# Transformer stack: self- and cross-attention, gated experts, routers, layer norms

A Trainium2 kernel in raw Bass, and a series of changes to it. Each change is traced through the code, then its result is given.

The kernel keeps activations transposed in SBUF, with features on 128 partitions in `KD` = 2 blocks and T = 2048 tokens along the free dimension, and runs layer norms, attentions, routers and expert layers in turn. Inside each layer the tensor engine fills PSUM banks of `m.ps`, the vector and scalar engines evacuate them, and the sync engine moves weights and results. In `cross_attention`, scores pass through a maximum, a subtract, an exponential, a transpose, a value matmul, a normalisation and a transpose back, with two-slot buffers indexed by `n % 2` or `i % 2`. In `self_attention`, scores use banks 2 to 5 and values accumulate in bank 6, which is copied to `o` and stored to DRAM for the final division. Counting semaphores order all of this; early `sem_inc` calls give credits, so that a wait for a free slot passes on the first trips.

## The inputs

The reference program's inputs, by name, type and shape:

~~~text
x: float32 [2, 1024, 256]
ctx_1024: float32 [2, 77, 256]
mask_1x1xSxS2_ik0: int32 [1, 1, 1024, 77]
mask_BxS2_ik0: int32 [2, 77]
L0_xattn_qkv_w: float32 [768, 256]
L0_xattn_qkv_b: float32 [768]
L0_xattn_sa_out_w: float32 [256, 256]
L0_xattn_sa_out_b: float32 [256]
L0_xattn_in_proj_w: float32 [768, 256]
L0_xattn_in_proj_b: float32 [768]
L0_xattn_mha_out_w: float32 [256, 256]
L0_xattn_mha_out_b: float32 [256]
L0_xattn_lin1_w: float32 [1024, 256]
L0_xattn_lin1_b: float32 [1024]
L0_xattn_lin2_w: float32 [256, 1024]
L0_xattn_lin2_b: float32 [256]
L0_xattn_ln1_g: float32 [256]
L0_xattn_ln1_b: float32 [256]
L0_xattn_ln2_g: float32 [256]
L0_xattn_ln2_b: float32 [256]
L0_xattn_ln3_g: float32 [256]
L0_xattn_ln3_b: float32 [256]
L0_ffn_ln_g: float32 [256]
L0_ffn_ln_b: float32 [256]
L0_ffn_wq: float32 [256, 256]
L0_ffn_wk: float32 [256, 256]
L0_ffn_wv: float32 [256, 256]
L0_ffn_wo: float32 [256, 256]
L0_ffn_gate_w: float32 [8, 256]
L0_ffn_w1: float32 [8, 256, 1024]
L0_ffn_b1: float32 [8, 1024]
L0_ffn_w2: float32 [8, 1024, 256]
L0_ffn_b2: float32 [8, 256]
L1_xattn_wq: float32 [256, 256]
L1_xattn_bq: float32 [256]
L1_xattn_wk: float32 [256, 256]
L1_xattn_bk: float32 [256]
L1_xattn_wv: float32 [256, 256]
L1_xattn_bv: float32 [256]
L1_xattn_wo: float32 [256, 256]
L1_xattn_bo: float32 [256]
L1_ffn_router_w: float32 [256, 8]
L1_ffn_up_w: float32 [8, 256, 1024]
L1_ffn_down_w: float32 [8, 1024, 256]
L2_xattn_wq: float32 [256, 256]
L2_xattn_wk: float32 [256, 256]
L2_xattn_wv: float32 [256, 256]
L2_xattn_wo: float32 [256, 256]
L2_xattn_rel_bias: float32 [32, 16]
L2_ffn_rw1: float32 [256, 256]
L2_ffn_rb1: float32 [256]
L2_ffn_rw2: float32 [256, 8]
L2_ffn_rb2: float32 [8]
L2_ffn_we1: float32 [8, 256, 1024]
L2_ffn_be1: float32 [8, 1024]
L2_ffn_we2: float32 [8, 1024, 256]
L2_ffn_be2: float32 [8, 256]
L3_xattn_Wq: float32 [256, 256]
L3_xattn_bq: float32 [256]
L3_xattn_Wk: float32 [256, 256]
L3_xattn_bk: float32 [256]
L3_xattn_Wv: float32 [256, 256]
L3_xattn_bv: float32 [256]
L3_xattn_Wp: float32 [256, 256]
L3_xattn_bp: float32 [256]
L3_ffn_w1: float32 [256, 1024]
L3_ffn_b1: float32 [1024]
L3_ffn_w2: float32 [1024, 256]
L3_ffn_b2: float32 [256]
~~~

## The kernel

This version passes the check below. Parts that the changes do not touch are left out, as marked.

~~~python
from contextlib import ExitStack, contextmanager
import numpy as np
import concourse.bass as bass
from concourse import mybir
F32 = mybir.dt.float32
F32R = mybir.dt.float32r
I32 = mybir.dt.int32
ALU = mybir.AluOpType
ACT = mybir.ActivationFunctionType
AX = mybir.AxisListType.X
P = 128
B, S, D = 2, 1024, 256
T = B * S
KD = D // P
CH = 512
NC = T // CH
S2 = 77
FF = 1024
NF = FF // P
E = 8
EPS = 1e-5
MAGIC = 1.5 * 2.0 ** 23
FIX = 256.0
BIG = 1e30
NT = S // P
BUCKETS = 32
OFFS = S + S2 - 1
SH = 32
SD = D // SH
HG = 4
NG = SH // HG
NKC = S // P
VECS = [
# ... lines 34 to 40 left out
VEC_AT = {}
for _name, _k in VECS:
    VEC_AT[_name] = sum(k for nm, k in VECS[:len(VEC_AT)])
NVEC = sum(k for _, k in VECS)
@contextmanager
def phase(nc, names):
    with ExitStack() as ctx:
        sems = [ctx.enter_context(nc.semaphore(name)) for name in names]
        yield sems
        with nc.Block() as block:
            @block.gpsimd
            def _(pool):
                for s in sems:
                    pool.sem_clear(s)
# ... lines 55 to 60 left out
def wait_apart(m, eng, sem, value):
    eng.wait_ge(sem, value)
    eng.sem_inc(m.passed, 1)
# ... lines 64 to 67 left out
        def _(pe):
            for c, cc in chunks(pe):
                pe.wait_ge(centred, c + 1)
                for k in range(KD):
                    mm = pe.matmul(m.ps[:, cc, :], m.mean_w[:, :], src[:, k, tok(c)], start=k == 0, stop=k == KD - 1)
                mm.then_inc(mean, 1)
            for c, cc in chunks(pe):
                pe.wait_ge(squared, c + 1)
                pe.wait_ge(root, c + 1)
                for k in range(KD):
                    mm = pe.matmul(m.ps[:, 2 + cc, :], m.mean_w[:, :], m.sq[:, cc, k, :], start=k == 0, stop=k == KD - 1)
                mm.then_inc(var, 1)
        @block.vector
        def _(dve):
            dve.sem_inc(centred, 2)
            for c, cc in chunks(dve):
                dve.wait_ge(mean, c + 1)
                for k in range(KD):
                    ins = dve.tensor_tensor(dst[:, k, tok(c)], src[:, k, tok(c)], m.ps[:, cc, :], ALU.subtract)
                ins.then_inc(centred, 1)
            for c, cc in chunks(dve):
                dve.wait_ge(root, 2 + c + 1)
                dve.wait_ge(scaled, c + 1)
                dve.reciprocal(m.rs[:, cc, :], m.std[:, tok(c)]).then_inc(recip, 1)
            if gain:
                for c, cc in chunks(dve):
                    dve.wait_ge(scaled, 2 + c + 1)
                    dve.tensor_scalar(dst[:, 0, tok(c)], dst[:, 0, tok(c)], m.col(gain, 0), m.col(shift, 0), ALU.mult, ALU.add)
                    dve.tensor_scalar(dst[:, 1, tok(c)], dst[:, 1, tok(c)], m.col(gain, 1), m.col(shift, 1), ALU.mult, ALU.add)
        @block.scalar
        def _(act):
            act.sem_inc(root, 2)
            for c, cc in chunks(act):
                act.wait_ge(centred, 2 + c + 1)
                wait_apart(m, act, var, c + 1)
                act.activation(m.sq[:, cc, :, :], dst[:, :, tok(c)], ACT.Square).then_inc(squared, 1)
            for c, cc in chunks(act):
                wait_apart(m, act, var, 2 + c + 1)
                act.activation(m.std[:, tok(c)], m.ps[:, 2 + cc, :], ACT.Sqrt, bias=m.eps[:, 0:1]).then_inc(root, 1)
        @block.gpsimd
        def _(pool):
            pool.sem_inc(var, 2)
            pool.sem_inc(scaled, 2)
            for c, cc in chunks(pool):
                wait_apart(m, pool, recip, c + 1)
                for k in range(KD):
                    ins = pool.tensor_tensor(dst[:, k, tok(c)], dst[:, k, tok(c)], m.rs[:, cc, :], ALU.mult)
                ins.then_inc(scaled, 1)
def load_weights(nc, m, slots):
    with phase(nc, ["weights_in"]) as (loaded,), nc.Block() as block:
        @block.sync
        def _(sp):
            for slot, w in slots:
                sp.dma_start(m.wp[:, slot], w.rearrange("(k p) n -> p k n", p=P)).then_inc(loaded, 16)
            sp.wait_ge(loaded, 16 * len(slots))
# ... lines 123 to 125 left out
        def _(pe):
            for c, cc in chunks(pe):
                for j in range(KD):
                    pe.wait_ge(evac, 2 * c + j + 1)
                    for k in range(KD):
                        mm = pe.matmul(m.ps[:, 2 * cc + j, :], m.wp[:, slot, k, j * P:(j + 1) * P], src[:, k, tok(c)],
                                       start=k == 0, stop=k == KD - 1)
                    mm.then_inc(full, 1)
        if plus is None:
            @block.scalar
            def _(act):
                act.sem_inc(evac, 4)
                for c, cc in chunks(act):
                    for j in range(KD):
                        wait_apart(m, act, full, 2 * c + j + 1)
                        act.activation(dst[:, j, tok(c)], m.ps[:, 2 * cc + j, :], func,
                                       bias=m.col(bias, j) if bias else 0.0).then_inc(evac, 1)
        else:
            @block.vector
            def _(dve):
                dve.sem_inc(evac, 4)
                for c, cc in chunks(dve):
                    for j in range(KD):
                        dve.wait_ge(full, 2 * c + j + 1)
                        dve.scalar_tensor_tensor(out=dst[:, j, tok(c)], in0=m.ps[:, 2 * cc + j, :],
                                                 scalar=m.col(bias, j) if bias else 0.0,
                                                 in1=plus[:, j, tok(c)], op0=ALU.add, op1=ALU.add).then_inc(evac, 1)
def add(nc, m, name, dst, src):
    with nc.Block() as block:
        @block.vector
        def _(dve):
            for c, cc in chunks(dve):
                dve.tensor_tensor(dst[:, :, tok(c)], dst[:, :, tok(c)], src[:, :, tok(c)], ALU.add)
def cross_attention(nc, m, name, src, dst, heads, adjust, scale, bq, bk, bv_row, io):
# ... lines 160 to 164 left out
    NU = NT * nr
    names = ["in", "kv_full", "kv_evac", "ones_col", "diag", "q_full", "q_evac", "s_full", "adj1", "adjusted",
             "s_max", "s_sub", "exp", "t_full", "floor", "t_evac", "o_full", "o_rec", "o_norm", "oT_full", "oT_evac",
             "adj_in", "adj_out", "tb_full", "tb_evac", "tb_out", "bias_in0", "bias_in1"]
    with ExitStack() as ctx:
        sems = ctx.enter_context(phase(nc, [f"{name}_{s}" for s in names]))
        (loaded, kv_full, kv_evac, ones_col, diag, q_full, q_evac, s_full, adj1, adjusted, s_max, s_sub, exp_done,
         t_full, floor, t_evac, o_full, o_rec, o_norm, oT_full, oT_evac, adj_in, adj_out, tb_full, tb_evac, tb_out,
         bias_in0, bias_in1) = sems
        bias_in = [bias_in0, bias_in1]
        def sb(nm, shape, dt=F32):
            return ctx.enter_context(nc.sbuf_tensor(f"{name}_{nm}", shape, dt))
# ... lines 177 to 181 left out
        bv = sb("bv", [1, D])
        one = sb("one", [1, S2])
        qT = sb("qT", [P, KD, S])
        sc = sb("sc", [P, 2, hv, S2])
        pr = sb("pr", [P, 2, hv, S2])
        prT = sb("prT", [S2, 2, hv, P])
        mx = sb("mx", [P, 2, hv])
        rec = sb("rec", [P, heads])
        on = sb("on", [P, 2, D])
        if adjust == "replace":
            mask_i = sb("mask_i", [P, NT, S2], I32)
            keep = sb("keep", [P, NT, S2])
            low = sb("low", [P, NT, S2])
        if adjust == "keep":
            mask_i = sb("mask_i", [P, B, S2], I32)
# ... lines 197 to 200 left out
        if adjust == "bias":
# ... lines 202 to 205 left out
            by_off_d = nc.dram_tensor("bias_by_offset", (heads, OFFS), F32).ap()
# ... lines 207 to 214 left out
        def _(sp):
# ... lines 216 to 222 left out
            if adjust == "keep":
                for b in range(B):
                    sp.dma_start(mask_i[:, b, :], io["mask_b"][b:b + 1, :].broadcast_to([P, S2])).then_inc(loaded, 16)
                sp.dma_start(mask_c[:, :], io["mask_bT"]).then_inc(loaded, 16)
            if adjust == "bias":
# ... lines 228 to 238 left out
        def _(pe):
# ... lines 240 to 260 left out
            with pe.Fori(0, B) as b:
# ... lines 262 to 268 left out
                def scores_of(n):
# ... lines 270 to 272 left out
                    for j in range(nj):
                        fb, h = (hv * r + 4 * j) // hb, (hv * r + 4 * j) % hb
                        mm = pe.matmul(m.ps[:, 2 * (n % 2) + j, 0:4 * S2], qT[:, fb, i * P:(i + 1) * P],
                                       k_diag[:, bass.ds(b, 1), fb, h:h + 4, :].rearrange("p a h s -> p (a h s)"),
                                       start=True, stop=True)
                    mm.then_inc(s_full, 1)
                def turn(n):
                    pe.wait_ge(exp_done, b * NU + n + 3)
                    pe.wait_ge(t_evac, b * NU + n + 1)
                    for hh in range(hv):
                        mm = pe.transpose(m.ps[0:S2, 4 + hh // 4, (hh % 4) * P:(hh % 4 + 1) * P], pr[:, n % 2, hh, :], m.ident[:, :])
                    mm.then_inc(t_full, 1)
                def values(n):
                    i, r = n // nr, n % nr
                    pe.wait_ge(t_evac, b * NU + n + 2)
                    if r == 0:
                        pe.wait_ge(o_norm, b * NT + i + 1)
                    for hh in range(hv):
                        h = hv * r + hh
                        mm = pe.matmul(m.ps[:, 6, h * (d + 1):(h + 1) * (d + 1)], prT[:, n % 2, hh, :],
                                       val[:, bass.ds(b, 1), h, :].rearrange("p a e -> p (a e)"), start=True, stop=True)
                    mm.then_inc(o_full, 1)
                def back(i):
                    pe.wait_ge(o_norm, b * NT + i + 2)
                    pe.wait_ge(oT_evac, b * NT + i + 1)
                    for k in range(KD):
                        mm = pe.transpose(m.ps[:, 7, k * P:(k + 1) * P], on[:, i % 2, k * P:(k + 1) * P], m.ident[:, :])
                    mm.then_inc(oT_full, 1)
                pe.wait_ge(q_evac, b * 4 + 4)
                scores_of(0)
                scores_of(1)
                for n in range(NU + 3):
                    if n + 2 < NU:
# ... lines 306 to 313 left out
        def _(act):
            act.sem_inc(t_evac, 1)
            act.sem_inc(oT_evac, 1)
            act.sem_inc(exp_done, 2)
            for j in range(KD):
                act.wait_ge(kv_full, j + 1)
# ... lines 320 to 334 left out
            with act.Fori(0, B) as b:
# ... lines 336 to 345 left out
                for n in range(NU + 3):
# ... lines 347 to 349 left out
                        act.wait_ge(t_full, b * NU + n + 3)
                        act.wait_ge(o_full, b * NU + n + 1)
                        act.activation(prT[:, n % 2].rearrange("s (c h) q -> s c h q", c=2),
                                       m.ps[0:S2, 4:6, :].rearrange("s c (h q) -> s c h q", q=P), ACT.Copy).then_inc(t_evac, 1)
                    if n >= 3 and (n - 3) % nr == nr - 1:
                        i = (n - 3) // nr
                        wait_apart(m, act, oT_full, b * NT + i + 3)
                        act.activation(dst[:, :, bass.ds(b * S + i * P, P)],
                                       m.ps[:, 7, 0:D].rearrange("p (k q) -> p k q", k=KD), ACT.Copy).then_inc(oT_evac, 1)
        @block.gpsimd
        def _(pool):
            pool.sem_inc(o_full, 2)
            pool.sem_inc(t_full, 2)
            pool.sem_inc(oT_full, 2)
        @block.vector
        def _(dve):
            dve.sem_inc(s_read, 2)
            dve.sem_inc(o_norm, 1)
            dve.wait_ge(loaded, 16 * n_in)
            if adjust == "keep":
# ... lines 370 to 373 left out
                for b in range(B):
                    ins = dve.tensor_copy(val[:, b, :, d:d + 1].rearrange("s h a -> s (h a)"),
                                          keep_c[:, b:b + 1].broadcast_to([S2, heads]))
                ins.then_inc(ones_col, 1)
                dve.wait_ge(adj1, 3)
# ... lines 379 to 386 left out
            for b in range(B):
                for k in range(KD):
                    dve.tensor_tensor(k_diag[:, b, k], kT[:, k, b * S2:(b + 1) * S2].unsqueeze(1).broadcast_to([P, hb, S2]),
                                      rows[:, :].unsqueeze(2).broadcast_to([P, hb, S2]), ALU.mult).then_inc(diag, 1)
            with dve.Fori(0, B) as b:
                def soft(n):
                    i, r = n // nr, n % nr
                    at = b * NU + n + 1
                    s3, s4 = sc[:, n % 2], by_bank(sc[:, n % 2])
                    dve.wait_ge(s_full, at)
                    dve.wait_ge(exp_done, at)
                    source = m.ps[:, 2 * (n % 2):2 * (n % 2) + nj, 0:4 * S2].rearrange("p j (h s) -> p j h s", s=S2)
                    if adjust == "replace":
                        k4 = keep[:, i:i + 1, :].unsqueeze(1).broadcast_to([P, nj, 4, S2])
                        l3 = low[:, i:i + 1, :].broadcast_to([P, hv, S2])
                        dve.tensor_tensor(s4, source, k4, ALU.mult).then_inc(adj_out, 1)
                        dve.wait_ge(adj_out, at + 2)
                        dve.tensor_tensor(s3, s3, l3, ALU.add).then_inc(adjusted, 1)
                    if adjust == "keep":
                        l4 = low[:, bass.ds(b, 1), :].unsqueeze(1).broadcast_to([P, nj, 4, S2])
                        dve.tensor_tensor(s4, source, l4, ALU.add).then_inc(adjusted, 1)
                    if adjust == "bias":
                        dve.wait_ge(bias_in[i % 2], b * (8 * NT) + 16 * (i // 2 + 1))
                        dve.tensor_tensor(s4, source, by_bank(bias_t[:, i % 2, hv * r:hv * (r + 1)]), ALU.add).then_inc(adjusted, 1)
                    if adjust:
                        dve.wait_ge(adjusted, at + credit(adjusted))
                        source = s4
                    dve.tensor_reduce(mx[:, n % 2, :].rearrange("p (j h) -> p j h", j=nj), source, AX, ALU.max).then_inc(s_max, 1)
                    dve.wait_ge(s_max, at)
                    dve.tensor_tensor(s4, source, mx[:, n % 2, :].rearrange("p (j h) -> p j h", j=nj).unsqueeze(3).broadcast_to([P, nj, 4, S2]),
                                      ALU.subtract).then_inc(s_sub, 1)
                def norm(i):
                    o = m.ps[:, 6, 0:heads * (d + 1)].rearrange("p (h e) -> p h e", e=d + 1)
                    dve.wait_ge(o_full, b * NU + (i + 1) * nr + 2)
                    if adjust == "keep":
                        dve.tensor_scalar(rec[:, :].unsqueeze(2), o[:, :, d:d + 1], 1e-30, None, ALU.max).then_inc(floor, 1)
                        dve.wait_ge(floor, b * NT + i + 1)
                        dve.reciprocal(rec[:, :], rec[:, :]).then_inc(o_rec, 1)
                    else:
                        dve.reciprocal(rec[:, :].unsqueeze(2), o[:, :, d:d + 1]).then_inc(o_rec, 1)
                    dve.wait_ge(o_rec, b * NT + i + 1)
                    dve.wait_ge(oT_full, b * NT + i + 1)
                    dve.tensor_tensor(on[:, i % 2, :].rearrange("p (h e) -> p h e", e=d), o[:, :, 0:d],
                                      rec[:, :].unsqueeze(2).broadcast_to([P, heads, d]), ALU.mult).then_inc(o_norm, 1)
                for n in range(NU + 2):
                    if n < NU:
                        soft(n)
                    if n >= 2 and (n - 2) % nr == nr - 1:
                        norm((n - 2) // nr)
def experts(nc, m, name, src, dst, n_exp, func, w1_d, w2_d, b1, b2, mode, gates_d=None):
# ... lines 437 to 439 left out
    RING = 4
    LAG = 2
    names = ["w1_in", "w2_in", "w_high", "w1_split", "w2_split", "gate_in0", "gate_in1", "src_high", "src_split", "h_full", "h_raw", "h_high",
             "h_split", "y_step", "y_evac", "y_tmp"]
    with ExitStack() as ctx:
# ... lines 445 to 448 left out
        def sb(nm, shape, dt=F32):
            return ctx.enter_context(nc.sbuf_tensor(f"{name}_{nm}", shape, dt))
# ... lines 451 to 477 left out
        TURN = 2 if n_exp == 1 else 2 * per_chunks
        @block.sync
        def _(sp):
            def load(e, par):
                ex = bass.ds(e, 1)
                for raw, w_d, w_in, w_split in ((raw1, w1_d, w1_in, w1_split), (raw2, w2_d, w2_in, w2_split)):
                    if not (isinstance(e, int) and e == 0):
                        sp.wait_ge(w_split, e)
                    sp.dma_start(raw[:, :, :], w_d[ex].rearrange("a (k p) n -> p (a k) n", p=P)).then_inc(w_in, 16)
                if mode == "gated":
                    if not (isinstance(e, int) and e < 2):
                        sp.wait_ge(y_evac, e * (2 * per_chunks) + 4 - 2 * per_chunks)
                    sp.dma_start(gate[:, par, :], gates_d[ex].broadcast_to([P, T])).then_inc(gate_in[par], 16)
            for e in range(slots):
                load(e, e)
            if n_exp > 1:
                with sp.Fori(1, n_exp // 2) as i:
                    for par in range(2):
                        load(i * 2 + par, par)
# ... lines 497 to 535 left out
        def _(act):
            act.sem_inc(h_raw, RING)
            for c, cc in chunks(act):
                act.activation(xh[:, :, tok(c)], src[:, :, tok(c)], ACT.Copy).then_inc(src_high, 1)
            for e, par, c, j in units(act):
                for f in range(NF):
                    if b1 is None:
                        bias = 0.0
                    elif n_exp == 1:
                        bias = m.col(b1, f)
                    else:
                        bias = m.vec[:, bass.ds(e * NF + (VEC_AT[b1] + f), 1)]
                    wait_apart(m, act, h_full, j * NF + f + 1)
                    wait_apart(m, act, h_split, j * NF + f + 1)
                    act.activation(hr[:, f % RING, :], m.ps[:, f % 4, 0:width], func, bias=bias).then_inc(h_raw, 1)
# ... lines 551 to 569 left out
        def _(dve):
# ... lines 571 to 591 left out
            for unit, (e, par, c, j) in enumerate(units(dve)):
                for f in range(NF):
                    J = j * NF + f
# ... lines 595 to 605 left out
def feed_forward(nc, m, name, src, dst, n_exp, func, w1_d, w2_d, b1, b2, mode, gates_d=None):
# ... lines 607 to 610 left out
    with ExitStack() as ctx:
# ... lines 612 to 615 left out
        w1 = ctx.enter_context(nc.sbuf_tensor(f"{name}_w1", [P, 2, KD, FF], F32))
        w2 = ctx.enter_context(nc.sbuf_tensor(f"{name}_w2", [P, 2, NF, D], F32))
        h = ctx.enter_context(nc.sbuf_tensor(f"{name}_h", [P, 2, NF, CH], F32))
        yt = ctx.enter_context(nc.sbuf_tensor(f"{name}_yt", [P, 2, CH], F32))
        if mode == "gated":
            gate = ctx.enter_context(nc.sbuf_tensor(f"{name}_gate", [P, 2, T], F32))
        if mode == "fixed":
            HW = 4 * CH
            n_ = ctx.enter_context(nc.sbuf_tensor(f"{name}_n", [P, HW], F32))
            fl = ctx.enter_context(nc.sbuf_tensor(f"{name}_fl", [P, HW], F32))
            g0 = ctx.enter_context(nc.sbuf_tensor(f"{name}_g0", [P, HW], F32))
            g1 = ctx.enter_context(nc.sbuf_tensor(f"{name}_g1", [P, HW], F32))
            b1s = ctx.enter_context(nc.sbuf_tensor(f"{name}_b1s", [P, NF], F32))
# ... lines 629 to 651 left out
        def _(sp):
            def load(e, par):
                ex = bass.ds(e, 1)
                sp.dma_start(w1[:, par], w1_d[ex].rearrange("a (k p) n -> p (a k) n", p=P)).then_inc(w_in[par], 16)
                sp.dma_start(w2[:, par], w2_d[ex].rearrange("a (k p) n -> p (a k) n", p=P)).then_inc(w_in[par], 16)
                if mode == "gated":
                    sp.dma_start(gate[:, par, :], gates_d[ex].broadcast_to([P, T])).then_inc(gate_in[par], 16)
            for par in range(min(n_exp, 2)):
                load(par, par)
            if n_exp > 1:
                with sp.Fori(1, n_exp // 2) as i:
                    for par in range(2):
                        sp.wait_ge(y_evac, i * (4 * per_chunks) + 4 - 4 * per_chunks + 2 * per_chunks * (par + 1))
                        load(i * 2 + par, par)
# ... lines 666 to 703 left out
        def _(act):
# ... lines 705 to 707 left out
            for e, par, c, slot, j in units(act):
                for f in range(NF):
# ... lines 710 to 730 left out
                    if mode == "blocks":
                        hv = hv.rearrange("p (b q) -> p b q", b=B)
                    act.activation(hv, bank(f % 4), func, bias=bias).then_inc(h_evac, 1)
        @block.gpsimd
        def _(pool):
            pool.sem_inc(y_full, 4)
            pool.sem_inc(summed, 1)
            if mode == "fixed":
                for c, cc in chunks(pool):
                    for hf in range(2):
                        half = 2 * c + hf
                        pool.wait_ge(g1_done, half + 1)
                        pool.wait_ge(g0_done, half + 1)
                        pool.tensor_tensor(g1[:, :], g1[:, :], g0[:, :], ALU.subtract).then_inc(diff, 1)
# ... lines 745 to 796 left out
def router(nc, m, name, src, w_d, b_d, top, gates_d, tri_d):
    names = ["in", "full", "logit", "max", "shifted", "exp", "above", "equal", "ahead", "beat", "rank", "kept",
             "gate", "sum", "rec", "out", "t_full", "t_evac", "stored"]
    NTT = T // P
    with ExitStack() as ctx:
# ... lines 802 to 804 left out
        def sb(nm, shape):
            return ctx.enter_context(nc.sbuf_tensor(f"{name}_{nm}", shape, F32))
# ... lines 807 to 816 left out
        def _(sp):
            sp.dma_start(w[:, :, :], w_d.rearrange("(k p) e -> p k e", p=P)).then_inc(loaded, 16)
            sp.dma_start(tri[:, :, :], tri_d).then_inc(loaded, 16)
            if b_d is not None:
                sp.dma_start(bias[:, :], b_d.broadcast_to([P, E])).then_inc(loaded, 16)
            sp.wait_ge(t_evac, 4)
            sp.dma_start(gates_d, gT[:, :]).then_inc(stored, 16)
            sp.wait_ge(stored, 16)
        @block.tensor
        def _(pe):
            pe.wait_ge(loaded, 16 * n_in)
            for i in range(NTT):
                for k in range(KD):
                    mm = pe.matmul(m.ps[:, 0, i * E:(i + 1) * E], src[:, k, i * P:(i + 1) * P], w[:, k, :],
                                   start=k == 0, stop=k == KD - 1)
            mm.then_inc(full, 1)
            pe.wait_ge(out, 1)
            for c in range(NC):
                for i in range(4 * c, 4 * c + 4):
                    mm = pe.transpose(m.ps[0:E, 4 + c, (i % 4) * P:(i % 4 + 1) * P], g[:, i, :], m.ident[:, :])
                mm.then_inc(t_full, 1)
        @block.scalar
        def _(act):
            act.wait_ge(shifted, 1)
            act.activation(ex[:, :, :], sh[:, :, :], ACT.Exp).then_inc(exp_done, 1)
            for c in range(NC):
                act.wait_ge(t_full, c + 1)
                act.activation(gT[:, c * CH:(c + 1) * CH], m.ps[0:E, 4 + c, :], ACT.Copy).then_inc(t_evac, 1)
        @block.vector
        def _(dve):
# ... lines 847 to 849 left out
            if b_d is not None:
                dve.tensor_tensor(lg[:, :, :], p3, bias[:, :].unsqueeze(1).broadcast_to([P, NTT, E]), ALU.add).then_inc(logit, 1)
            else:
                dve.tensor_copy(lg[:, :, :], p3).then_inc(logit, 1)
            dve.wait_ge(logit, 1)
            dve.tensor_reduce(col[:, :], lg[:, :, :], AX, ALU.max).then_inc(s_max, 1)
            dve.wait_ge(s_max, 1)
            dve.tensor_tensor(sh[:, :, :], lg[:, :, :], col[:, :].unsqueeze(2).broadcast_to([P, NTT, E]), ALU.subtract).then_inc(shifted, 1)
            dve.wait_ge(shifted, 1)
            for i in range(NTT):
# ... lines 860 to 866 left out
            dve.wait_ge(equal, 1)
            dve.tensor_tensor(eq[:, :, :, :], eq[:, :, :, :], tri[:, :, :].unsqueeze(1).broadcast_to([P, NTT, E, E]), ALU.mult).then_inc(ahead, 1)
            dve.wait_ge(ahead, 1)
            dve.tensor_tensor(gt[:, :, :, :], gt[:, :, :, :], eq[:, :, :, :], ALU.add).then_inc(beat, 1)
            dve.wait_ge(beat, 1)
            dve.tensor_reduce(rank[:, :, :], gt[:, :, :, :], AX, ALU.add).then_inc(rank_done, 1)
            dve.wait_ge(rank_done, 1)
            dve.tensor_scalar(rank[:, :, :], rank[:, :, :], float(top), None, ALU.is_lt).then_inc(kept, 1)
# ... lines 875 to 877 left out
            dve.wait_ge(gate_done, 1)
            dve.tensor_reduce(col[:, :], g[:, :, :], AX, ALU.add).then_inc(sum_done, 1)
            dve.wait_ge(sum_done, 1)
            dve.reciprocal(col[:, :], col[:, :]).then_inc(rec_done, 1)
            dve.wait_ge(rec_done, 1)
            dve.tensor_tensor(g[:, :, :], g[:, :, :], col[:, :].unsqueeze(2).broadcast_to([P, NTT, E]), ALU.mult).then_inc(out, 1)
def self_attention(nc, m, src, dst, io):
    names = ["const", "vg_set", "v_full", "v_evac", "w_in", "job_full", "job_evac", "high", "keys", "v_group", "max_full", "max_part",
             "max_both", "max_ready", "s_full", "exp", "pv", "o_evac", "o_out0", "o_out1", "o_in", "sum_in", "recip", "recip_out",
             "spread"]
    with ExitStack() as ctx:
# ... lines 889 to 892 left out
        def sb(nm, shape, dt=F32):
            return ctx.enter_context(nc.sbuf_tensor(f"self_{nm}", shape, dt))
# ... lines 895 to 910 left out
        o_d = nc.dram_tensor("self_out", (D, T), F32).ap()
        sum_d = nc.dram_tensor("self_sum", (SH, T), F32).ap()
        rec_d = nc.dram_tensor("self_rec", (SH, T), F32).ap()
        block = ctx.enter_context(nc.Block())
        FIRST_BANKS = [7, 2, 3, 4]
        STEPS = 2 * NKC
        UNITS = HG * NT * 2
        PER = UNITS // STEPS
        JOB_AT = {3: 0, 5: 1, 7: 2, 9: 3}
        def idx(g, b, n):
            return g * (2 * n) + b * n
        def jobs_before(g, b):
# ... lines 923 to 931 left out
        def _(sp):
            def load(g):
                for z, nm in enumerate(("s_wq", "s_wk")):
                    sp.dma_start(w[:, z], io[nm][g].rearrange("a (k p) n -> p (a k) n", p=P)).then_inc(w_in, 16)
            sp.dma_start(wv[:, :, :], io["s_wv"].rearrange("(k p) n -> p k n", p=P)).then_inc(const, 16)
            sp.dma_start(rows[:, :], io["s_rows"]).then_inc(const, 16)
            load(slice(0, 1))
            def body(g, b, nxt, project):
                if b == 0 and project:
                    sp.wait_ge(job_full, g * 12 + 8)
                    load(bass.ds(g + 1, 1))
                for half in range(2):
                    sp.wait_ge(o_evac, idx(g, b, 2) + half + 2)
                    at = slice(b * S + half * CH, b * S + half * CH + CH)
                    for j in range(HG):
                        sp.dma_start(o_d[bass.ds(g * 32 + 8 * j, SD), at], o[32 * j:32 * j + SD, half, :]).then_inc(o_out[half], 16)
                    sp.dma_start(sum_d[bass.ds(g * HG, HG), at], o[SD:P:32, half, :]).then_inc(o_out[half], 16)
            groups(sp, body)
            for half in range(2):
                sp.wait_ge(o_out[half], 80 + 80 * 2 * NG)
            sp.dma_start(sums[:, :], sum_d.rearrange("h (a n) -> (h a) n", n=SH * T // P)).then_inc(sum_in, 16)
            sp.dma_start(dst[:, :, :], o_d.rearrange("(k p) n -> p k n", p=P)).then_inc(o_in, 16)
            sp.wait_ge(recip, 1)
            sp.dma_start(rec_d.rearrange("h (a n) -> (h a) n", n=SH * T // P), sums[:, :]).then_inc(recip_out, 16)
            sp.wait_ge(recip_out, 16)
            for h in range(SH):
                k, p = h * SD // P, h * SD % P
                sp.dma_start(src[p:p + SD, k, :], rec_d[h:h + 1, :].broadcast_to([SD, T])).then_inc(spread, 16)
        @block.tensor
        def _(pe):
# ... lines 962 to 975 left out
            def max_unit(g, b, un):
                j, i, half = un // (2 * NT), un // 2 % NT, un % 2
                if i == 0 and half == 0:
                    pe.wait_ge(keys, idx(g, b, HG) + j + 1)
                pe.wait_ge(max_part, idx(g, b, UNITS) + un + 1)
                pe.matmul(m.ps[:, un % 2, :], q[:, b, i * P:(i + 1) * P], km[:, b, j, half * CH:(half + 1) * CH],
                          start=True, stop=True).then_inc(max_full, 1)
# ... lines 983 to 990 left out
            def body(g, b, nxt, projects):
                before = jobs_before(g, b)
                def turn_maxima(half):
                    pe.wait_ge(job_evac, before + half)
                    for i in range(4):
                        mm = pe.transpose(m.ps[:, 7, i * P:(i + 1) * P], mt[:, half * 4 + i, :], m.ident[:, :])
                    mm.then_inc(job_full, 1)
                def values(s):
                    half, kc = s // NKC, s % NKC
                    pe.wait_ge(exp_done, idx(g, b, 2 * STEPS) + 2 * s + 2 + 2)
                    if s == 0:
                        pe.wait_ge(v_group, idx(g, b, 1) + 1)
                    if kc == 0:
                        pe.wait_ge(o_evac, idx(g, b, 2) + half + 1)
                    for j in range(HG):
                        mm = pe.matmul(m.ps[32 * j:32 * j + 32, 6, :], vg[:, b, kc, j, :], pr[:, s % 2, j, :],
                                       start=kc == 0, stop=kc == NKC - 1)
                    mm.then_inc(pv, 1)
                def next_max(s, i):
                    if nxt is not None:
                        max_unit(*nxt, s * PER + i)
                pe.wait_ge(max_ready, idx(g, b, 1) + 1)
                turn_maxima(0)
                for s in range(STEPS):
                    half, kc = s // NKC, s % NKC
                    next_max(s, 0)
                    for pair in range(2):
                        if kc == 0 and pair == 0:
                            pe.wait_ge(job_evac, before + half + 1)
                        pe.wait_ge(exp_done, idx(g, b, 2 * STEPS) + 2 * s + pair + 1)
                        for jj in range(2):
                            mm = pe.matmul(m.ps[:, 2 + 2 * pair + jj, :], km[:, b, 2 * pair + jj, kc * P:(kc + 1) * P],
                                           qm[:, half * CH:(half + 1) * CH], start=True, stop=True)
                        mm.then_inc(s_full, 1)
                        next_max(s, 1 + pair)
                    if s >= 1:
                        values(s - 1)
# ... lines 1028 to 1030 left out
                    if projects and s in JOB_AT:
# ... lines 1032 to 1034 left out
                        project(7, JOB_AT[s], b)
                values(STEPS - 1)
            groups(pe, body)
        @block.scalar
        def _(act):
            act.sem_inc(exp_done, 2)
            act.sem_inc(o_evac, 1)
            for i in range(B * NKC):
                act.wait_ge(v_full, i + 1)
                act.activation(v[:, i], m.ps[:, i % 2, 0:D].rearrange("p (h d) -> p h d", d=SD), ACT.Copy).then_inc(v_evac, 1)
            def high_part(r, bank, job):
                act.wait_ge(job_full, job + 1)
                if not isinstance(job, int) or job >= 2:
# ... lines 1048 to 1050 left out
                high_part(job % 4, FIRST_BANKS[job % 4], job)
            def body(g, b, nxt, projects):
                before = jobs_before(g, b)
                for s in range(STEPS):
                    act.wait_ge(pv, idx(g, b, STEPS) + s + 1)
                    for pair in range(2):
                        act.wait_ge(s_full, idx(g, b, 2 * STEPS) + 2 * s + pair + 2)
                        act.activation(pr[:, s % 2, 2 * pair:2 * pair + 2, :], m.ps[:, 2 + 2 * pair:4 + 2 * pair, :], ACT.Exp,
                                       scale=1.0 / float(np.float32(np.sqrt(SD)))).then_inc(exp_done, 1)
                        if pair == 0 and projects and s - 1 in JOB_AT:
                            high_part(JOB_AT[s - 1], 7, before + 2 + JOB_AT[s - 1])
                    if s in (NKC, STEPS - 1):
                        half = s // NKC - (s == NKC)
                        act.wait_ge(pv, idx(g, b, STEPS) + NKC * (half + 1) + 2)
                        act.wait_ge(o_out[half], idx(g, b, 80) + 80)
                        act.activation(o[:, half, :], m.ps[:, 6, :], ACT.Copy).then_inc(o_evac, 1)
            groups(act, body)
        @block.gpsimd
        def _(pool):
            pool.sem_inc(pv, 2)
            pool.sem_inc(s_full, 1)
            for half in range(2):
                pool.sem_inc(o_out[half], 80)
            pool.memset(vg[:, :, :, :, :], 0.0).then_inc(vg_set, 1)
            pool.wait_ge(vg_set, 1)
# ... lines 1076 to 1087 left out
            def body(g, b, nxt, projects):
                if nxt is not None:
                    if not isinstance(g, int):
                        wait_apart(m, pool, job_evac, jobs_before(g, b))
                        wait_apart(m, pool, s_full, idx(g, b, 2 * STEPS) + 1)
                    else:
                        pool.wait_ge(job_evac, jobs_before(g, b))
                        pool.wait_ge(s_full, idx(g, b, 2 * STEPS) + 1)
                    spread_keys(nxt[1])
                    pool.wait_ge(pv, idx(g, b, STEPS) + 2)
                    pick_values(*nxt)
            groups(pool, body)
# ... lines 1100 to 1103 left out
        def _(dve):
# ... lines 1105 to 1118 left out
            def max_unit(g, b, un):
                j, i, half = un // (2 * NT), un // 2 % NT, un % 2
                dve.wait_ge(max_full, idx(g, b, UNITS) + un + 1)
                dve.tensor_reduce(mp[:, i, j, half:half + 1], m.ps[:, un % 2, :], AX, ALU.max).then_inc(max_part, 1)
                if un == UNITS - 1:
                    dve.wait_ge(max_part, idx(g, b, UNITS) + UNITS + 2)
                    dve.tensor_tensor(mf[:, :, :], mp[:, :, :, 0:1].rearrange("p i j a -> p i (j a)"),
                                      mp[:, :, :, 1:2].rearrange("p i j a -> p i (j a)"), ALU.max).then_inc(max_both, 1)
                    dve.wait_ge(max_both, idx(g, b, 1) + 2)
                    dve.tensor_scalar(mt[:, :, 24:P:32], mf[:, :, :], -1.0, None, ALU.mult).then_inc(max_ready, 1)
            for job in range(8):
# ... lines 1130 to 1134 left out
            def body(g, b, nxt, projects):
# ... lines 1136 to 1141 left out
                for s in range(STEPS):
                    if projects and s - 2 in JOB_AT:
                        r = JOB_AT[s - 2]
                        if r == 2:
                            dve.wait_ge(keys, idx(*nxt, HG) + HG)
                        split(r, b, 7, before + 2 + r, idx(g, b, 4) + 8 + r + 1)
                    if nxt is not None:
# ... lines 1149 to 1158 left out
def build(nc, io, out):
# ... lines 1160 to 1162 left out
    with ExitStack() as ctx:
        def sb(name, shape, dt=F32):
            return ctx.enter_context(nc.sbuf_tensor(name, shape, dt))
        m.ps = ctx.enter_context(nc.psum_tensor("ps", [P, 8, 512], F32))
# ... lines 1167 to 1175 left out
        m.passed = ctx.enter_context(nc.semaphore("passed"))
        gates_d = [nc.dram_tensor(f"gates{i}", (E, T), F32).ap() for i in range(2)]
        with phase(nc, ["x_in", "const_set"]) as (x_in, const_set), nc.Block() as block:
            @block.sync
            def _(sp):
                sp.dma_start(x[:, :, :], io["xT"].rearrange("(k p) n -> p k n", p=P)).then_inc(x_in, 16)
                sp.dma_start(m.vec[:, :], io["vec"]).then_inc(x_in, 16)
                sp.dma_start(m.ident[:, :], io["ident"]).then_inc(x_in, 16)
                sp.wait_ge(x_in, 48)
            @block.vector
            def _(dve):
                dve.memset(m.mean_w[:, :], 1.0 / D)
                dve.memset(m.eps[:, :], EPS)
                dve.memset(m.quarter[:, :], 0.25).then_inc(const_set, 1)
                dve.wait_ge(const_set, 1)
        def norm(name, src, dst, g=None, b=None):
            with ExitStack() as sc:
                m.sq = sc.enter_context(nc.sbuf_tensor(f"{name}_sq", [P, 2, KD, CH], F32))
                m.std = sc.enter_context(nc.sbuf_tensor(f"{name}_std", [P, T], F32))
                m.rs = sc.enter_context(nc.sbuf_tensor(f"{name}_rs", [P, 2, CH], F32))
                layer_norm(nc, m, name, src, dst, g, b)
        @contextmanager
        def scratch(i):
            with nc.sbuf_tensor(f"u{i}", [P, KD, T], F32) as u, nc.sbuf_tensor(f"t{i}", [P, KD, T], F32) as t:
                yield u, t
        def store(src):
            with phase(nc, ["stored"]) as (stored,), nc.Block() as block:
                @block.sync
                def _(sp):
                    sp.dma_start(out.rearrange("(k p) n -> p k n", p=P), src[:, :, :]).then_inc(stored, 16)
                    sp.wait_ge(stored, 16)
        with scratch(0) as (u, t):
# ... lines 1208 to 1213 left out
            cross_attention(nc, m, "xa", u, t, 8, None, 1.0 / float(np.sqrt(np.float32(32))), "a_bq", "a_bk", io["a_bv"], io)
            linear(nc, m, "ao", t, 1, n, bias="a_bo", plus=u)
        norm("n2", n, n, "ln2_g", "ln2_b")
        experts(nc, m, "fa", n, n, 1, ACT.Relu, io["fa_w1"], io["fa_w2"], "fa_b1", "fa_b2", "dense")
        norm("n3", n, n, "ln3_g", "ln3_b")
        add(nc, m, "r0", x, n)
        norm("n4", x, n)
        with scratch(1) as (u, t):
            norm("n5", n, u, "lni_g", "lni_b")
            self_attention(nc, m, u, t, io)
            load_weights(nc, m, [(0, io["s_wo"])])
            linear(nc, m, "wo", t, 0, n, plus=n)
        experts(nc, m, "f0", n, x, E, ACT.Gelu, io["f0_w1"], io["f0_w2"], "f0_b1", "f0_b2", "blocks")
        norm("n6", x, n)
        with scratch(2) as (u, t):
            load_weights(nc, m, [(s, io[f"b_w{k}"]) for s, k in enumerate("qokv")])
            cross_attention(nc, m, "xb", n, t, 16, "replace", 0.25, "b_bq", "b_bk", io["b_bv"], io)
            linear(nc, m, "bo", t, 1, x, bias="b_bo", plus=x)
        norm("n7", x, n)
        router(nc, m, "r1", n, io["r1_w"], None, 4, gates_d[0], io["tri"])
        experts(nc, m, "f1", n, x, E, ACT.Gelu_apprx_tanh, io["f1_w1"], io["f1_w2"], None, None, "gated", gates_d[0])
        norm("n8", x, n)
        with scratch(3) as (u, t):
            load_weights(nc, m, [(s, io[f"c_w{k}"]) for s, k in enumerate("qokv")])
            cross_attention(nc, m, "xc", n, t, 16, "bias", 1.0, None, None, None, io)
            linear(nc, m, "co", t, 1, x, plus=x)
        norm("n9", x, n)
        with scratch(4) as (u, t):
            load_weights(nc, m, [(0, io["r2_w1"])])
            linear(nc, m, "rh", n, 0, u, bias="r2_b1", func=ACT.Silu)
            router(nc, m, "r2", u, io["r2_w2"], io["r2_b2"], 2, gates_d[1], io["tri"])
        add(nc, m, "r2x", x, n)
        experts(nc, m, "f2", n, x, E, ACT.Silu, io["f2_w1"], io["f2_w2"], "f2_b1", "f2_b2", "gated", gates_d[1])
        norm("n10", x, n)
        with scratch(5) as (u, t):
            load_weights(nc, m, [(s, io[f"d_w{k}"]) for s, k in enumerate("qokv")])
            cross_attention(nc, m, "xd", n, t, 16, "keep", 0.25, "d_bq", "d_bk", io["d_bv"], io)
            linear(nc, m, "do", t, 1, x, bias="d_bo", plus=x)
        norm("n11", x, n)
        feed_forward(nc, m, "f3", n, x, 1, None, io["f3_w1"], io["f3_w2"], "f3_b1", "f3_b2", "fixed")
        store(x)
def bucket(offset):
    half, exact = BUCKETS // 2, BUCKETS // 4
    r = np.abs(offset)
    far = np.log(np.maximum(r, 1).astype(np.float32) / np.float32(exact)) / np.float32(np.log(128 / exact)) * np.float32(half - exact)
    return half * (offset > 0) + np.where(r < exact, r, np.minimum(exact + far.astype(np.int32), half - 1))
def lay_out(a):
    f = lambda v: np.asarray(v)
# ... lines 1262 to 1313 left out
def kernel(**inputs):
# ... lines 1315 to 1319 left out
    io = {name: nc.dram_tensor(f"in_{name}", v.shape, mybir.dt.from_np(v.dtype), kind="ExternalInput").ap()
          for name, v in laid.items()}
    out = nc.dram_tensor("out", (D, T), F32, kind="ExternalOutput").ap()
# ... lines 1323 to 1326 left out
~~~

## The check

Each version is built for the chip and then run in the instruction-level simulator with its race detector on. The run must end, and the outputs must be finite and agree with the reference within bounds. A version can fail by a data race (a PSUM bank conflict among them), a semaphore race, a deadlock, NaN or inf, wrong values, a read of memory that it has not written, or a refusal by the build. The simulator fills memory that was never written with NaN and refuses most reads of bytes that still belong to an earlier tile.

## Change 1, to the kernel above

~~~diff
--- before.py
+++ after.py
@@ -185,9 +185,9 @@
         sc = sb("sc", [P, 2, hv, S2])
         pr = sb("pr", [P, 2, hv, S2])
         prT = sb("prT", [S2, 2, hv, P])
-        mx = sb("mx", [P, 2, hv])
+        mx = sb("mx", [P, hv])
         rec = sb("rec", [P, heads])
-        on = sb("on", [P, 2, D])
+        on = sb("on", [P, D])
         if adjust == "replace":
             mask_i = sb("mask_i", [P, NT, S2], I32)
             keep = sb("keep", [P, NT, S2])
@@ -296,7 +296,7 @@
                     pe.wait_ge(o_norm, b * NT + i + 2)
                     pe.wait_ge(oT_evac, b * NT + i + 1)
                     for k in range(KD):
-                        mm = pe.transpose(m.ps[:, 7, k * P:(k + 1) * P], on[:, i % 2, k * P:(k + 1) * P], m.ident[:, :])
+                        mm = pe.transpose(m.ps[:, 7, k * P:(k + 1) * P], on[:, k * P:(k + 1) * P], m.ident[:, :])
                     mm.then_inc(oT_full, 1)
                 pe.wait_ge(q_evac, b * 4 + 4)
                 scores_of(0)
@@ -353,14 +353,14 @@
                                        m.ps[0:S2, 4:6, :].rearrange("s c (h q) -> s c h q", q=P), ACT.Copy).then_inc(t_evac, 1)
                     if n >= 3 and (n - 3) % nr == nr - 1:
                         i = (n - 3) // nr
-                        wait_apart(m, act, oT_full, b * NT + i + 3)
+                        wait_apart(m, act, oT_full, b * NT + i + 2)
                         act.activation(dst[:, :, bass.ds(b * S + i * P, P)],
                                        m.ps[:, 7, 0:D].rearrange("p (k q) -> p k q", k=KD), ACT.Copy).then_inc(oT_evac, 1)
         @block.gpsimd
         def _(pool):
             pool.sem_inc(o_full, 2)
             pool.sem_inc(t_full, 2)
-            pool.sem_inc(oT_full, 2)
+            pool.sem_inc(oT_full, 1)
         @block.vector
         def _(dve):
             dve.sem_inc(s_read, 2)
@@ -411,9 +411,9 @@
                     if adjust:
                         dve.wait_ge(adjusted, at + credit(adjusted))
                         source = s4
-                    dve.tensor_reduce(mx[:, n % 2, :].rearrange("p (j h) -> p j h", j=nj), source, AX, ALU.max).then_inc(s_max, 1)
+                    dve.tensor_reduce(mx[:, :].rearrange("p (j h) -> p j h", j=nj), source, AX, ALU.max).then_inc(s_max, 1)
                     dve.wait_ge(s_max, at)
-                    dve.tensor_tensor(s4, source, mx[:, n % 2, :].rearrange("p (j h) -> p j h", j=nj).unsqueeze(3).broadcast_to([P, nj, 4, S2]),
+                    dve.tensor_tensor(s4, source, mx[:, :].rearrange("p (j h) -> p j h", j=nj).unsqueeze(3).broadcast_to([P, nj, 4, S2]),
                                       ALU.subtract).then_inc(s_sub, 1)
                 def norm(i):
                     o = m.ps[:, 6, 0:heads * (d + 1)].rearrange("p (h e) -> p h e", e=d + 1)
@@ -426,7 +426,7 @@
                         dve.reciprocal(rec[:, :].unsqueeze(2), o[:, :, d:d + 1]).then_inc(o_rec, 1)
                     dve.wait_ge(o_rec, b * NT + i + 1)
                     dve.wait_ge(oT_full, b * NT + i + 1)
-                    dve.tensor_tensor(on[:, i % 2, :].rearrange("p (h e) -> p h e", e=d), o[:, :, 0:d],
+                    dve.tensor_tensor(on[:, :].rearrange("p (h e) -> p h e", e=d), o[:, :, 0:d],
                                       rec[:, :].unsqueeze(2).broadcast_to([P, heads, d]), ALU.mult).then_inc(o_norm, 1)
                 for n in range(NU + 2):
                     if n < NU:
@@ -1198,6 +1198,7 @@
         def scratch(i):
             with nc.sbuf_tensor(f"u{i}", [P, KD, T], F32) as u, nc.sbuf_tensor(f"t{i}", [P, KD, T], F32) as t:
                 yield u, t
+        stop = [STOP]
         def store(src):
             with phase(nc, ["stored"]) as (stored,), nc.Block() as block:
                 @block.sync
@@ -1217,6 +1218,8 @@
         experts(nc, m, "fa", n, n, 1, ACT.Relu, io["fa_w1"], io["fa_w2"], "fa_b1", "fa_b2", "dense")
         norm("n3", n, n, "ln3_g", "ln3_b")
         add(nc, m, "r0", x, n)
+        if STOP == 1:
+            return store(x)
         norm("n4", x, n)
         with scratch(1) as (u, t):
             norm("n5", n, u, "lni_g", "lni_b")
@@ -1224,19 +1227,27 @@
             load_weights(nc, m, [(0, io["s_wo"])])
             linear(nc, m, "wo", t, 0, n, plus=n)
         experts(nc, m, "f0", n, x, E, ACT.Gelu, io["f0_w1"], io["f0_w2"], "f0_b1", "f0_b2", "blocks")
+        if STOP == 2:
+            return store(x)
         norm("n6", x, n)
         with scratch(2) as (u, t):
             load_weights(nc, m, [(s, io[f"b_w{k}"]) for s, k in enumerate("qokv")])
             cross_attention(nc, m, "xb", n, t, 16, "replace", 0.25, "b_bq", "b_bk", io["b_bv"], io)
             linear(nc, m, "bo", t, 1, x, bias="b_bo", plus=x)
+        if STOP == 3:
+            return store(x)
         norm("n7", x, n)
         router(nc, m, "r1", n, io["r1_w"], None, 4, gates_d[0], io["tri"])
         experts(nc, m, "f1", n, x, E, ACT.Gelu_apprx_tanh, io["f1_w1"], io["f1_w2"], None, None, "gated", gates_d[0])
+        if STOP == 4:
+            return store(x)
         norm("n8", x, n)
         with scratch(3) as (u, t):
             load_weights(nc, m, [(s, io[f"c_w{k}"]) for s, k in enumerate("qokv")])
             cross_attention(nc, m, "xc", n, t, 16, "bias", 1.0, None, None, None, io)
             linear(nc, m, "co", t, 1, x, plus=x)
+        if STOP == 5:
+            return store(x)
         norm("n9", x, n)
         with scratch(4) as (u, t):
             load_weights(nc, m, [(0, io["r2_w1"])])
@@ -1244,6 +1255,8 @@
             router(nc, m, "r2", u, io["r2_w2"], io["r2_b2"], 2, gates_d[1], io["tri"])
         add(nc, m, "r2x", x, n)
         experts(nc, m, "f2", n, x, E, ACT.Silu, io["f2_w1"], io["f2_w2"], "f2_b1", "f2_b2", "gated", gates_d[1])
+        if STOP == 6:
+            return store(x)
         norm("n10", x, n)
         with scratch(5) as (u, t):
             load_weights(nc, m, [(s, io[f"d_w{k}"]) for s, k in enumerate("qokv")])
@@ -1252,6 +1265,7 @@
         norm("n11", x, n)
         feed_forward(nc, m, "f3", n, x, 1, None, io["f3_w1"], io["f3_w2"], "f3_b1", "f3_b2", "fixed")
         store(x)
+STOP = 9
 def bucket(offset):
     half, exact = BUCKETS // 2, BUCKETS // 4
     r = np.abs(offset)
~~~

The change reduces `mx` and `on` in `cross_attention` to single buffers, lowers the initial `oT_full` credit and the scalar engine's wait by one each, and adds early returns on `STOP`. Two things are to be checked: whether `norm(i)` writes `on` only after the transposes of `back(i - 1)` have read it, and whether each `soft` reduction overwrites `mx` only after the previous subtract has read it.

`norm(i)` writes `on` after `dve.wait_ge(oT_full, b * NT + i + 1)`. The counter starts at 1 from `pool.sem_inc(oT_full, 1)` and gains one per `back`. At b = 0, `norm(1)` waits for 2, which only `back(0)` supplies, so `on` is not overwritten before `back(i - 1)` has read it. The scalar wait at `i + 2` still means `back(i)`.

The call for "xa" passes `adjust` as None, so before its reduction `soft` waits only on `s_full` and `exp_done`. At b = 0, `soft(1)` has `at` = 2. The credit `act.sem_inc(exp_done, 2)` meets that wait with no exponential run, and `s_full` counts score matmuls, whose first two units are issued before the loop.

In `soft(0)` the wait on `s_max` stands before the subtract, and the subtract signals `s_sub`, which `soft` does not await. The reduction of `soft(1)` thus writes `mx` unordered against the subtract of `soft(0)` reading it. One queue is no substitute: the Trainium skill's VectorE page says the drain between operations is no data-visibility fence.

Verdict: it fails with a data race.

Result: the version failed with a data race.

~~~text
RaceCondition: Single-core race (core 0)
WRITE(xa_mx) without proper synchronization with prior op READ(xa_mx) which is DVE instruction #50, but this WRITE is only synchronized with DVE instructions through #49.
Prior Instruction I-1720 : DVE TensorTensor wait:S[xa_s_max]>=R[DVE_tmp_1714] out=[dt.float32@xa_sc_set:[[1232, 128], [1, 616]]] in=[dt.float32@ps_set:[[4096, 128], [512, 2], [1, 308]], dt.float32@xa_mx_set:[[8, 128], [1, 8], [0, 77]]] op=AluOpType.subtract  update:S[xa_s_sub]++1
Current Instruction I-1725 : DVE TensorReduce wait:S[xa_exp]>=R[DVE_tmp_1721] out=[dt.float32@xa_mx_set:[[8, 128], [1, 8]]] in=[dt.float32@ps_set+1024:[[4096, 128], [512, 2], [77, 4], [1, 77]]] op=AluOpType.max axis=AxisListType.X  update:S[xa_s_max]++1
~~~

## Change 2, to the kernel above

This one passes the check and is taken as given; later changes start from it.

~~~diff
--- before.py
+++ after.py
@@ -1198,6 +1198,7 @@
         def scratch(i):
             with nc.sbuf_tensor(f"u{i}", [P, KD, T], F32) as u, nc.sbuf_tensor(f"t{i}", [P, KD, T], F32) as t:
                 yield u, t
+        stop = [STOP]
         def store(src):
             with phase(nc, ["stored"]) as (stored,), nc.Block() as block:
                 @block.sync
@@ -1232,11 +1233,15 @@
         norm("n7", x, n)
         router(nc, m, "r1", n, io["r1_w"], None, 4, gates_d[0], io["tri"])
         experts(nc, m, "f1", n, x, E, ACT.Gelu_apprx_tanh, io["f1_w1"], io["f1_w2"], None, None, "gated", gates_d[0])
+        if STOP == 4:
+            return store(x)
         norm("n8", x, n)
         with scratch(3) as (u, t):
             load_weights(nc, m, [(s, io[f"c_w{k}"]) for s, k in enumerate("qokv")])
             cross_attention(nc, m, "xc", n, t, 16, "bias", 1.0, None, None, None, io)
             linear(nc, m, "co", t, 1, x, plus=x)
+        if STOP == 5:
+            return store(x)
         norm("n9", x, n)
         with scratch(4) as (u, t):
             load_weights(nc, m, [(0, io["r2_w1"])])
@@ -1244,6 +1249,8 @@
             router(nc, m, "r2", u, io["r2_w2"], io["r2_b2"], 2, gates_d[1], io["tri"])
         add(nc, m, "r2x", x, n)
         experts(nc, m, "f2", n, x, E, ACT.Silu, io["f2_w1"], io["f2_w2"], "f2_b1", "f2_b2", "gated", gates_d[1])
+        if STOP == 6:
+            return store(x)
         norm("n10", x, n)
         with scratch(5) as (u, t):
             load_weights(nc, m, [(s, io[f"d_w{k}"]) for s, k in enumerate("qokv")])
@@ -1252,6 +1259,7 @@
         norm("n11", x, n)
         feed_forward(nc, m, "f3", n, x, 1, None, io["f3_w1"], io["f3_w2"], "f3_b1", "f3_b2", "fixed")
         store(x)
+STOP = 9
 def bucket(offset):
     half, exact = BUCKETS // 2, BUCKETS // 4
     r = np.abs(offset)
~~~

## Change 3, on top of change 2

~~~diff
--- before.py
+++ after.py
@@ -353,7 +353,7 @@
                                        m.ps[0:S2, 4:6, :].rearrange("s c (h q) -> s c h q", q=P), ACT.Copy).then_inc(t_evac, 1)
                     if n >= 3 and (n - 3) % nr == nr - 1:
                         i = (n - 3) // nr
-                        wait_apart(m, act, oT_full, b * NT + i + 3)
+                        wait_apart(m, act, oT_full, b * NT + i + 2)
                         act.activation(dst[:, :, bass.ds(b * S + i * P, P)],
                                        m.ps[:, 7, 0:D].rearrange("p (k q) -> p k q", k=KD), ACT.Copy).then_inc(oT_evac, 1)
         @block.gpsimd
@@ -1218,6 +1218,8 @@
         experts(nc, m, "fa", n, n, 1, ACT.Relu, io["fa_w1"], io["fa_w2"], "fa_b1", "fa_b2", "dense")
         norm("n3", n, n, "ln3_g", "ln3_b")
         add(nc, m, "r0", x, n)
+        if STOP == 1:
+            return store(x)
         norm("n4", x, n)
         with scratch(1) as (u, t):
             norm("n5", n, u, "lni_g", "lni_b")
@@ -1225,11 +1227,15 @@
             load_weights(nc, m, [(0, io["s_wo"])])
             linear(nc, m, "wo", t, 0, n, plus=n)
         experts(nc, m, "f0", n, x, E, ACT.Gelu, io["f0_w1"], io["f0_w2"], "f0_b1", "f0_b2", "blocks")
+        if STOP == 2:
+            return store(x)
         norm("n6", x, n)
         with scratch(2) as (u, t):
             load_weights(nc, m, [(s, io[f"b_w{k}"]) for s, k in enumerate("qokv")])
             cross_attention(nc, m, "xb", n, t, 16, "replace", 0.25, "b_bq", "b_bk", io["b_bv"], io)
             linear(nc, m, "bo", t, 1, x, bias="b_bo", plus=x)
+        if STOP == 3:
+            return store(x)
         norm("n7", x, n)
         router(nc, m, "r1", n, io["r1_w"], None, 4, gates_d[0], io["tri"])
         experts(nc, m, "f1", n, x, E, ACT.Gelu_apprx_tanh, io["f1_w1"], io["f1_w2"], None, None, "gated", gates_d[0])
~~~

The change lowers the scalar engine's `oT_full` wait in `cross_attention` by one, keeps the initial credit of two, and adds early returns for three more values of `STOP`. Two things are to be checked: whether `oT_full` at `b * NT + i + 2` implies that `back(i)` has filled bank 7 of `m.ps`, and whether `back(i + 1)` rewrites that bank only after the copy into `dst`.

`pool.sem_inc(oT_full, 2)` gives a credit of two, and each `back` adds one after its transposes into `m.ps[:, 7, ...]`. The scalar engine now waits for `b * NT + i + 2`. At b = 0, i = 0 that is 2, met by the credit with no transpose done; in general the count proves only `back(i - 1)`.

The last tile shows that no other wait helps. `back(7)` needs `norm(7)`, which needs every `values`, and the last of these waits on `t_evac` for the scalar engine's final copy into `prT`. `back(7)` therefore follows that copy, while the copy of tile 7 into `dst` waits for 9, which two credits and `back(0)` to `back(6)` supply. The scalar read of bank 7 is unordered against the tensor engine's write of it.

`back(i + 1)` waits on `oT_evac` for `b * NT + i + 2`; with a credit of one that requires copy i, so this direction holds. `STOP` is 9 and its branches are skipped. The PSUM page of the Trainium skill calls the first case a bank collision.

Verdict: it fails with a data race.

Result: the version failed with a data race.

~~~text
PsumBankConflict: PSUM bank conflict (core 0): Activation READ(ps) and the earlier PE WRITE(ps) both use PSUM bank 7, partitions 0-31, and nothing orders them: the earlier instruction is PE instruction #152 and engine Activation is only synchronized with PE instructions through #142. Two engines may not access one 2048-byte PSUM bank within the same 32-partition quadrant at the same time, reads included and whether or not their bytes overlap (here partitions 0-127 on PE and 0-127 on Activation): the bank is one single-ported RAM per partition and the hardware does not arbitrate. On trn2 the NEFF runs to completion and NRT reports TRAINIUM_NC_ERROR_TYPE_PSUM_COLLISION (NRT_EXEC_COMPLETED_WITH_ERR, code 1004), a colliding read can return corrupted data and a colliding Activation or DVE write is mostly dropped; measured for every pairing of a PE write, an Activation read or write and a DVE read or write in one block, clean across quadrants and across banks. Order the two with a semaphore wait, or put them on different banks. (neuron-cc's scheduler fences such pairs, in a pass concourse does not run; Tile serializes the accesses to each PSUM bank.)
[cut]
~~~

## Change 4, on top of change 2

~~~diff
--- before.py
+++ after.py
@@ -1038,7 +1038,6 @@
         @block.scalar
         def _(act):
             act.sem_inc(exp_done, 2)
-            act.sem_inc(o_evac, 1)
             for i in range(B * NKC):
                 act.wait_ge(v_full, i + 1)
                 act.activation(v[:, i], m.ps[:, i % 2, 0:D].rearrange("p (h d) -> p h d", d=SD), ACT.Copy).then_inc(v_evac, 1)
@@ -1054,7 +1053,7 @@
                 for s in range(STEPS):
                     act.wait_ge(pv, idx(g, b, STEPS) + s + 1)
                     for pair in range(2):
-                        act.wait_ge(s_full, idx(g, b, 2 * STEPS) + 2 * s + pair + 2)
+                        act.wait_ge(s_full, idx(g, b, 2 * STEPS) + 2 * s + pair + 1)
                         act.activation(pr[:, s % 2, 2 * pair:2 * pair + 2, :], m.ps[:, 2 + 2 * pair:4 + 2 * pair, :], ACT.Exp,
                                        scale=1.0 / float(np.float32(np.sqrt(SD)))).then_inc(exp_done, 1)
                         if pair == 0 and projects and s - 1 in JOB_AT:
@@ -1062,7 +1061,7 @@
                     if s in (NKC, STEPS - 1):
                         half = s // NKC - (s == NKC)
                         act.wait_ge(pv, idx(g, b, STEPS) + NKC * (half + 1) + 2)
-                        act.wait_ge(o_out[half], idx(g, b, 80) + 80)
+                        act.wait_ge(o_out[half], idx(g, b, 80))
                         act.activation(o[:, half, :], m.ps[:, 6, :], ACT.Copy).then_inc(o_evac, 1)
             groups(act, body)
         @block.gpsimd
@@ -1218,6 +1217,8 @@
         experts(nc, m, "fa", n, n, 1, ACT.Relu, io["fa_w1"], io["fa_w2"], "fa_b1", "fa_b2", "dense")
         norm("n3", n, n, "ln3_g", "ln3_b")
         add(nc, m, "r0", x, n)
+        if STOP == 1:
+            return store(x)
         norm("n4", x, n)
         with scratch(1) as (u, t):
             norm("n5", n, u, "lni_g", "lni_b")
@@ -1225,11 +1226,15 @@
             load_weights(nc, m, [(0, io["s_wo"])])
             linear(nc, m, "wo", t, 0, n, plus=n)
         experts(nc, m, "f0", n, x, E, ACT.Gelu, io["f0_w1"], io["f0_w2"], "f0_b1", "f0_b2", "blocks")
+        if STOP == 2:
+            return store(x)
         norm("n6", x, n)
         with scratch(2) as (u, t):
             load_weights(nc, m, [(s, io[f"b_w{k}"]) for s, k in enumerate("qokv")])
             cross_attention(nc, m, "xb", n, t, 16, "replace", 0.25, "b_bq", "b_bk", io["b_bv"], io)
             linear(nc, m, "bo", t, 1, x, bias="b_bo", plus=x)
+        if STOP == 3:
+            return store(x)
         norm("n7", x, n)
         router(nc, m, "r1", n, io["r1_w"], None, 4, gates_d[0], io["tri"])
         experts(nc, m, "f1", n, x, E, ACT.Gelu_apprx_tanh, io["f1_w1"], io["f1_w2"], None, None, "gated", gates_d[0])
~~~

The change removes the initial `o_evac` credit in `self_attention`, lowers the scalar engine's waits on `s_full` by one and `o_out` by 80, and adds early returns on `STOP`. Two things are to be checked: whether each exponential starts only after its own pair's score matmuls have signalled `s_full`, and whether the `o_evac` counts awaited by `values` and the sync engine can all be reached.

`pool.sem_inc(s_full, 1)` still gives `s_full` a credit of one. At g = 0, b = 0, s = 0, pair 0 the scalar engine now waits for 1, so the credit alone lets the exponential read `m.ps[:, 2:4, :]` before any score matmul. Its `pv` wait is 1, met by a credit of two.

Those banks are still in use. `FIRST_BANKS = [7, 2, 3, 4]` places job 6 in bank 3, and the vector engine works through the same jobs in `for job in range(8):`. The tensor engine waits on `job_evac` before its first score matmul, and only through `s_full` did the exponential inherit that order. It now reads bank 3 unordered against the vector engine's read, a collision by the Trainium skill's PSUM page even between reads.

Without its credit, `o_evac` is a second fault. `values(0)` awaits 1, which the half 0 copy supplies, and that copy awaits `pv` 10: two credits and `values(0)` to `values(7)`. The circle is a deadlock, but `values(0)` is issued at step 1, after the step 0 exponential has raced.

Verdict: it fails with a data race.

Result: the version failed with a data race.

~~~text
PsumBankConflict: PSUM bank conflict (core 0): Activation READ(ps) and the earlier DVE READ(ps) both use PSUM bank 3, partitions 0-31, and nothing orders them: the earlier instruction is DVE instruction #280 and engine Activation is only synchronized with DVE instructions through #279. Two engines may not access one 2048-byte PSUM bank within the same 32-partition quadrant at the same time, reads included and whether or not their bytes overlap (here partitions 0-127 on DVE and 0-127 on Activation): the bank is one single-ported RAM per partition and the hardware does not arbitrate. On trn2 the NEFF runs to completion and NRT reports TRAINIUM_NC_ERROR_TYPE_PSUM_COLLISION (NRT_EXEC_COMPLETED_WITH_ERR, code 1004), a colliding read can return corrupted data and a colliding Activation or DVE write is mostly dropped; measured for every pairing of a PE write, an Activation read or write and a DVE read or write in one block, clean across quadrants and across banks. Order the two with a semaphore wait, or put them on different banks. (neuron-cc's scheduler fences such pairs, in a pass concourse does not run; Tile serializes the accesses to each PSUM bank.)
[cut]
~~~
